# A change to a kernel

A Trainium2 kernel in Tile. Each change is traced through the code before it is run; then its result is given, and at the end why.

## The inputs

From the reference program:

~~~python
kernel_name = 'mk_adaln_ffn_d1_seqx_r2_f89b1b'
~~~

The reference program's inputs, by name, type and shape:

~~~text
x: float32 [8, 1024, 512]
cond_512: float32 [8, 256]
L0_cond_weight: float32 [512, 512]
L0_cond_bias: float32 [512]
L0_cond_affine_w: float32 [512, 256]
L0_cond_affine_b: float32 [512]
L0_ffn_router_w: float32 [64, 512]
L0_ffn_e_bias: float32 [64]
L0_ffn_gate_w: float32 [64, 512, 256]
L0_ffn_up_w: float32 [64, 512, 256]
L0_ffn_down_w: float32 [64, 256, 512]
L0_ffn_sh_gate_w: float32 [512, 1024]
L0_ffn_sh_up_w: float32 [512, 1024]
L0_ffn_sh_down_w: float32 [1024, 512]
~~~

## The kernel

This version passes the check below.

~~~python
from collections import deque
from contextlib import ExitStack
import concourse.bass as bass
import concourse.tile as tile
from concourse import mybir
from concourse._compat import with_exitstack
from concourse.masks import make_identity
F32 = mybir.dt.float32
F32R = mybir.dt.float32r
BF16 = mybir.dt.bfloat16
I32 = mybir.dt.int32
AF = mybir.ActivationFunctionType
ALU = mybir.AluOpType
AX = mybir.AxisListType
SYNC = mybir.DependencyInfo(mybir.DependencyClass.Sync, mybir.DependencyReason.DATA)
P = 128
C = 512
NB8 = 8
TOK = 8192
NG = 16
E = 64
H = 256
HS = 1024
CAP = TOK
SLOTS = 4
T_ALL = 576
T_STATIC = 528
BLOCK = 8
AHEAD = 3
@with_exitstack
def kernel_body(
    ctx: ExitStack,
    tc: tile.TileContext,
    x: bass.AP,
    cond_w: bass.AP,
    weight: bass.AP,
    bias: bass.AP,
    affine_w: bass.AP,
    affine_b: bass.AP,
    router_w: bass.AP,
    e_bias: bass.AP,
    gate_w: bass.AP,
    up_w: bass.AP,
    down_w: bass.AP,
    sh_gate_w: bass.AP,
    sh_up_w: bass.AP,
    sh_down_w: bass.AP,
    out: bass.AP,
):
    nc = tc.nc
    xf = x.rearrange("b l c -> (b l) c")
    EN = mybir.EngineType
    ordered = ExitStack()
    ordered.enter_context(tc.manual_schedule(engines={EN.PE, EN.Activation, EN.DVE, EN.SP}))
    dram = ctx.enter_context(tc.tile_pool(name="dram", bufs=1, space=bass.MemoryType.DRAM))
    wd = dram.tile([E, P, 6144], F32, name="wd")
    yd = dram.tile([TOK + P, C], F32, name="yd")
    tab = dram.tile([E * CAP + P, 2], I32, name="tab")
    const = ctx.enter_context(tc.tile_pool(name="const", bufs=1))
    psum = ctx.enter_context(tc.tile_pool(name="psum", bufs=1, space=bass.MemoryType.PSUM))
    def ps_gu(name):
        return psum.tile([P, 512], F32, tag="gu", bufs=2, name=name)
    def ps_dn(name):
        return psum.tile([P, 512], F32, tag="dn", bufs=4, name=name)
    def ps_tr(name):
        return psum.tile([P, 512], F32, tag="tr", bufs=1, name=name)
    def ps_rt(name):
        return psum.tile([P, 512], F32, tag="rt", bufs=1, name=name)
    idf = const.tile([P, P], F32, name="idf")
    make_identity(nc, idf)
    ones_bf = const.tile([P, P], BF16, name="ones_bf")
    nc.gpsimd.memset(ones_bf, 1.0)
    tri_bf = const.tile([P, P], BF16, name="tri_bf")
    nc.gpsimd.affine_select(
        tri_bf, ones_bf, pattern=[[1, P]], compare_op=ALU.is_gt, fill=0.0, base=0, channel_multiplier=-1
    )
    jmask = const.tile([P, 8, 8], F32, name="jmask")
    nc.gpsimd.memset(jmask, 0.0)
    for j in range(1, 8):
        nc.gpsimd.memset(jmask[:, j, 0:j], 1.0)
    base = const.tile([P, E], F32, name="base")
    base0 = const.tile([P, E], F32, name="base0")
    ebias = const.tile([P, E], F32, name="ebias")
    vals = const.tile([P, NG * 32, 2], I32, name="vals")
    posi = const.tile([P, NG * 32], I32, name="posi")
    low = const.tile([E, E], F32, name="low")
    onesf = const.tile([E, E], F32, name="onesf")
    nc.gpsimd.memset(onesf, 1.0)
    nc.gpsimd.affine_select(
        low, onesf, pattern=[[-1, E]], compare_op=ALU.is_gt, fill=0.0, base=0, channel_multiplier=1
    )
    eid64 = const.tile([E, 1], F32, name="eid64")
    nc.gpsimd.iota(eid64, pattern=[[0, 1]], base=-64 * 64, channel_multiplier=64, allow_small_or_imprecise_dtypes=True)
    wsp = ctx.enter_context(ExitStack())
    rpool = wsp.enter_context(tc.tile_pool(name="rpool", bufs=1))
    wpool = wsp.enter_context(tc.tile_pool(name="wpool", bufs=1))
    shp = wsp.enter_context(tc.tile_pool(name="shp", bufs=1))
    apool = wsp.enter_context(tc.tile_pool(name="apool", bufs=1))
    shw = {}
    def sh_load(j):
        gu = shp.tile([P, 2, 2, 512], F32R, name=f"shgu_{j}")
        for k, w_ in ((0, sh_gate_w), (1, sh_up_w)):
            rg = wpool.tile([P, 512], F32, tag="raw", bufs=3, name=f"shrg_{j}_{k}")
            nc.sync.dma_start(
                rg.rearrange("p (c f) -> p c f", c=4), w_[:, j * P : j * P + P].rearrange("(c p) f -> p c f", p=P)
            )
            nc.scalar.copy(gu[:, k, 0], rg)
            nc.vector.tensor_tensor(gu[:, k, 1], rg, gu[:, k, 0].bitcast(F32), ALU.subtract)
        rd = wpool.tile([P, 512], F32, tag="raw", bufs=3, name=f"shrd_{j}")
        nc.sync.dma_start(rd, sh_down_w[j * P : j * P + P, :])
        dn = shp.tile([P, 2, 512], F32R, name=f"shdn_{j}")
        nc.scalar.copy(dn[:, 0], rd)
        nc.vector.tensor_tensor(dn[:, 1], rd, dn[:, 0].bitcast(F32), ALU.subtract)
        shw[j] = (gu, dn)
    wth = apool.tile([P, 4, C], F32R, name="wth")
    wtl = apool.tile([P, 4, C], F32R, name="wtl")
    st = apool.tile([P, 4, NB8], F32, name="st")
    dt_ = apool.tile([P, 4, NB8], F32, name="dt_")
    bia = apool.tile([P, 4], F32, name="bia")
    rwt = apool.tile([P, 4, E], F32, name="rwt")
    xr = {}
    def x_load(g):
        xr[g] = []
        for t in range(4):
            v = apool.tile([P, C], F32, tag="xy", bufs=4, name=f"xr_{g}_{t}")
            r = g * 512 + t * P
            nc.sync.dma_start(v, xf[r : r + P, :])
            xr[g].append(v)
    aw = []
    for q in range(2):
        a_ = apool.tile([P, 2, 256], F32, tag="io", bufs=4, name=f"aw_{q}")
        nc.sync.dma_start(a_, affine_w[q * 256 : q * 256 + 256, :].rearrange("(q p) d -> p q d", p=P))
        aw.append(a_)
    cw = apool.tile([NB8, 256], F32, tag="sg", name="cw")
    nc.sync.dma_start(cw, cond_w)
    ab = apool.tile([P, 4], F32, name="ab")
    nc.sync.dma_start(ab, affine_b.rearrange("(q p) -> p q", p=P))
    wr = []
    for q in range(4):
        a_ = apool.tile([P, C], F32, tag="yh", bufs=4, name=f"wr_{q}")
        nc.sync.dma_start(a_, weight[q * P : q * P + P, :])
        wr.append(a_)
    x_load(0)
    nc.sync.dma_start(bia, bias.rearrange("(q p) -> p q", p=P))
    rw = apool.tile([E, C], F32, tag="y1", name="rw")
    nc.sync.dma_start(rw, router_w)
    nc.sync.dma_start(ebias, e_bias.rearrange("(o e) -> o e", o=1).to_broadcast((P, E)))
    awt = [apool.tile([P, C], F32, tag="io", bufs=4, name=f"awt_{d}") for d in range(2)]
    cwt = apool.tile([P, 2, NB8], F32, name="cwt")
    for d in range(2):
        pt = ps_gu(f"pawt_{d}")
        for q in range(4):
            nc.tensor.transpose(pt[:, q * P : q * P + P], aw[q // 2][:, q % 2, d * P : d * P + P], idf)
        nc.scalar.copy(awt[d], pt)
        pc = ps_rt(f"pcwt_{d}")
        nc.tensor.transpose(pc[:, :NB8], cw[:, d * P : d * P + P], idf[:NB8, :NB8])
        nc.vector.tensor_copy(cwt[:, d, :], pc[:, :NB8])
    pst = ps_rt("pst")
    for q in range(4):
        for d in range(2):
            nc.tensor.matmul(
                pst[:, q * NB8 : q * NB8 + NB8], awt[d][:, q * P : q * P + P], cwt[:, d, :], start=d == 0, stop=d == 1
            )
    for q in range(4):
        nc.vector.tensor_scalar(
            st[:, q, :], pst[:, q * NB8 : q * NB8 + NB8], 1.0 / 16.0, ab[:, q : q + 1], ALU.mult, ALU.add
        )
    s2 = apool.tile([P, 4, NB8], F32, name="s2")
    nc.vector.tensor_tensor(s2, st, st, ALU.mult)
    wt2 = [apool.tile([P, C], F32, tag="yl", bufs=4, name=f"wt2_{cc}") for cc in range(4)]
    for cc in range(4):
        pt = ps_dn(f"pwt_{cc}")
        for q in range(4):
            nc.tensor.transpose(pt[:, q * P : q * P + P], wr[q][:, cc * P : cc * P + P], idf)
        nc.scalar.copy(wth[:, cc, :], pt)
        nc.vector.tensor_tensor(wtl[:, cc, :], pt, wth[:, cc, :].bitcast(F32), ALU.subtract)
        nc.scalar.activation(wt2[cc], pt, AF.Square)
    xh = [None] * 4
    xl = [None] * 4
    def xt(g, cc):
        b = g // 2
        pt = ps_tr(f"xt_{g}_{cc}")
        for t in range(4):
            nc.tensor.transpose(pt[:, t * P : t * P + P], xr[g][t][:, cc * P : cc * P + P], idf)
        h_ = apool.tile([P, 512], F32R, tag="xh", bufs=4, name=f"xh_{g}_{cc}")
        l_ = apool.tile([P, 512], F32R, tag="xl", bufs=4, name=f"xl_{g}_{cc}")
        s = st[:, cc, b : b + 1]
        nc.scalar.activation(h_, pt, AF.Copy, scale=s)
        nc.vector.scalar_tensor_tensor(l_, pt, s, h_.bitcast(F32), ALU.mult, ALU.subtract)
        xh[cc], xl[cc] = h_, l_
    for cc in range(4):
        xt(0, cc)
    pd = ps_rt("pd")
    for q in range(4):
        for cc in range(4):
            nc.tensor.matmul(
                pd[:, q * NB8 : q * NB8 + NB8], wt2[cc][:, q * P : q * P + P], s2[:, cc, :], start=cc == 0, stop=cc == 3
            )
    dv = apool.tile([P, 32], F32, name="dv")
    nc.vector.tensor_scalar(dv, pd[:, :32], 1e-8, None, ALU.add)
    dq = apool.tile([P, 32], F32, name="dq")
    nc.scalar.activation(dq, dv, AF.Sqrt)
    d0 = apool.tile([P, 32], F32, name="d0")
    nc.vector.reciprocal(d0, dq)
    d1 = apool.tile([P, 32], F32, name="d1")
    nc.vector.tensor_tensor(d1, d0, d0, ALU.mult)
    nc.vector.tensor_tensor(d1, d1, dv, ALU.mult)
    nc.vector.tensor_scalar(d1, d1, -0.5, 1.5, ALU.mult, ALU.add)
    nc.vector.tensor_tensor(dt_.rearrange("p q b -> p (q b)"), d0, d1, ALU.mult)
    pr = ps_rt("pr")
    for cc in range(4):
        nc.tensor.transpose(pr[:, cc * E : cc * E + E], rw[:, cc * P : cc * P + P], idf[:E, :E])
    nc.vector.tensor_copy(rwt.rearrange("p c e -> p (c e)"), pr[:, : 4 * E])
    unit_raw = {}
    def unit_load(u):
        e, k = divmod(u, 6)
        raw = wpool.tile([P, 512], F32, tag="raw", bufs=3, name=f"raw_{u}")
        if k < 4:
            nc.sync.dma_start(raw[:, 0:H], gate_w[e, k * P : k * P + P, :])
            nc.sync.dma_start(raw[:, H : 2 * H], up_w[e, k * P : k * P + P, :])
        else:
            nc.sync.dma_start(raw, down_w[e, (k - 4) * P : (k - 4) * P + P, :])
        unit_raw[u] = raw
    def unit_split(u):
        raw = unit_raw.pop(u)
        sp_ = wpool.tile([P, 2, 512], F32R, tag="split", bufs=3, name=f"split_{u}")
        nc.scalar.copy(sp_[:, 0, :], raw)
        nc.vector.tensor_tensor(sp_[:, 1, :], raw, sp_[:, 0, :].bitcast(F32), ALU.subtract)
        return sp_
    n_units = 6 * E
    ustate = {"load": 0, "split": 0, "store": None, "acc": 0.0}
    def unit_step():
        if ustate["split"] >= n_units and ustate["store"] is None:
            return
        if ustate["store"] is not None:
            u, sp_ = ustate["store"]
            e, k = divmod(u, 6)
            nc.sync.dma_start(wd[e, :, k * 1024 : k * 1024 + 1024], sp_.rearrange("p b f -> p (b f)").bitcast(F32))
            ustate["store"] = None
        if ustate["split"] < ustate["load"]:
            u = ustate["split"]
            ustate["store"] = (u, unit_split(u))
            ustate["split"] += 1
        while ustate["load"] < min(n_units, ustate["split"] + 3):
            unit_load(ustate["load"])
            ustate["load"] += 1
    routing = deque()
    rate = [0.0]
    def advance():
        if routing:
            try:
                next(routing[0])
            except StopIteration:
                routing.popleft()
    def fill(n=1):
        for _ in range(n):
            advance()
        ustate["acc"] += rate[0]
        while ustate["acc"] >= 1.0:
            ustate["acc"] -= 1.0
            unit_step()
    scatters = []
    def route(g, lg):
        sc = rpool.tile([P, 256], F32, tag="sc", name=f"sc_{g}")
        nc.scalar.activation(sc, lg[:, :256], AF.Sigmoid)
        sb = rpool.tile([P, 256], F32, tag="r1", name=f"sb_{g}")
        nc.vector.tensor_tensor(
            sb.rearrange("p (t e) -> p t e", t=4),
            sc.rearrange("p (t e) -> p t e", t=4),
            ebias.unsqueeze(1).to_broadcast((P, 4, E)),
            ALU.add,
        )
        yield
        v = sb.rearrange("p (g i) -> p g i", i=8)
        h1 = rpool.tile([P, 32, 4], F32, tag="r2", name=f"h1_{g}")
        l1 = rpool.tile([P, 32, 4], F32, tag="r3", name=f"l1_{g}")
        nc.vector.tensor_tensor(h1, v[:, :, 0:4], v[:, :, 4:8], ALU.max)
        nc.vector.tensor_tensor(l1, v[:, :, 0:4], v[:, :, 4:8], ALU.min)
        h2 = rpool.tile([P, 32, 2], F32, tag="h2", name=f"h2_{g}")
        m2 = rpool.tile([P, 32, 2], F32, tag="m2", name=f"m2_{g}")
        l2 = rpool.tile([P, 32, 2], F32, tag="l2", name=f"l2_{g}")
        nc.vector.tensor_tensor(h2, h1[:, :, 0:2], h1[:, :, 2:4], ALU.max)
        nc.vector.tensor_tensor(m2, h1[:, :, 0:2], h1[:, :, 2:4], ALU.min)
        nc.vector.tensor_tensor(l2, l1[:, :, 0:2], l1[:, :, 2:4], ALU.max)
        nc.vector.tensor_tensor(l2, l2, m2, ALU.max)
        yield
        h3 = rpool.tile([P, 32, 1], F32, tag="h3", name=f"h3_{g}")
        m3 = rpool.tile([P, 32, 1], F32, tag="m3", name=f"m3_{g}")
        l3 = rpool.tile([P, 32, 1], F32, tag="l3", name=f"l3_{g}")
        nc.vector.tensor_tensor(h3, h2[:, :, 0:1], h2[:, :, 1:2], ALU.max)
        nc.vector.tensor_tensor(m3, h2[:, :, 0:1], h2[:, :, 1:2], ALU.min)
        nc.vector.tensor_tensor(l3, l2[:, :, 0:1], l2[:, :, 1:2], ALU.max)
        nc.vector.tensor_tensor(l3, l3, m3, ALU.max)
        gs = rpool.tile([P, 4, 8], F32, tag="gs", name=f"gs_{g}")
        nc.vector.tensor_tensor(gs.rearrange("p t i -> p (t i)"), h3.rearrange("p g o -> p (g o)"), l3.rearrange("p g o -> p (g o)"), ALU.add)
        yield
        gi = gs.unsqueeze(2).to_broadcast((P, 4, 8, 8))
        gj = gs.unsqueeze(3).to_broadcast((P, 4, 8, 8))
        gt = rpool.tile([P, 4, 8, 8], F32, tag="r2", name=f"gt_{g}")
        ge = rpool.tile([P, 4, 8, 8], F32, tag="r3", name=f"ge_{g}")
        nc.vector.tensor_tensor(gt, gi, gj, ALU.is_gt)
        nc.vector.tensor_tensor(ge, gi, gj, ALU.is_ge)
        yield
        nc.vector.tensor_tensor(
            ge.rearrange("p t j i -> p t (j i)"),
            ge.rearrange("p t j i -> p t (j i)"),
            jmask.rearrange("p j i -> p (j i)").unsqueeze(1).to_broadcast((P, 4, 64)),
            ALU.mult,
        )
        nc.vector.tensor_tensor(
            gt.rearrange("p t j i -> p (t j i)"), gt.rearrange("p t j i -> p (t j i)"), ge.rearrange("p t j i -> p (t j i)"), ALU.max
        )
        yield
        cnt = rpool.tile([P, 32], F32, tag="cnt", name=f"cnt_{g}")
        nc.vector.tensor_reduce(cnt, gt.rearrange("p t j i -> p (t j) i"), AX.X, ALU.add)
        pen = rpool.tile([P, 32], F32, tag="pen", name=f"pen_{g}")
        nc.vector.tensor_scalar(pen, cnt, 3.5, -1.0e30, ALU.is_gt, ALU.mult)
        msk = rpool.tile([P, 256], F32, tag="r3", name=f"msk_{g}")
        nc.vector.tensor_tensor(
            msk.rearrange("p (g i) -> p g i", i=8), v, pen.unsqueeze(2).to_broadcast((P, 32, 8)), ALU.add
        )
        yield
        mx = rpool.tile([P, 32], F32, tag="mx", name=f"mx_{g}")
        mr = rpool.tile([P, 256], F32, tag="r2", name=f"mr_{g}")
        for t in range(4):
            nc.vector.max(mx[:, t * 8 : t * 8 + 8], msk[:, t * E : t * E + E])
            if t == 1:
                yield
        for t in range(4):
            nc.vector.match_replace(mr[:, t * E : t * E + E], mx[:, t * 8 : t * 8 + 8], msk[:, t * E : t * E + E], -3.0e38)
            if t % 2 == 1:
                yield
        sel = rpool.tile([P, 256], BF16, tag="sel", name=f"sel_{g}")
        nc.vector.tensor_tensor(sel, mr, msk, ALU.is_lt)
        yield
        yield
        rk = ps_rt(f"rk_{g}")
        for t in range(4):
            for s in range(t + 1):
                nc.tensor.matmul(
                    rk[:, t * E : t * E + E],
                    tri_bf if s == t else ones_bf,
                    sel[:, s * E : s * E + E],
                    start=s == 0,
                    stop=s == t,
                )
        for s in range(4):
            nc.tensor.matmul(rk[:, 256 : 256 + E], ones_bf, sel[:, s * E : s * E + E], start=s == 0, stop=s == 3)
        yield
        pos = rpool.tile([P, 256], F32, tag="r1", name=f"pos_{g}")
        nc.vector.tensor_tensor(
            pos.rearrange("p (t e) -> p t e", t=4),
            rk[:, :256].rearrange("p (t e) -> p t e", t=4),
            base.unsqueeze(1).to_broadcast((P, 4, E)),
            ALU.add,
        )
        nc.vector.tensor_tensor(base, rk[:, 256 : 256 + E], base, ALU.add)
        nc.vector.tensor_tensor(pos, pos, sel, ALU.mult)
        yield
        p8 = rpool.tile([P, 32], F32, tag="p8", name=f"p8_{g}")
        for t in range(4):
            nc.vector.max(p8[:, t * 8 : t * 8 + 8], pos[:, t * E : t * E + E])
            if t == 1:
                yield
        nc.vector.tensor_scalar(posi[:, g * 32 : g * 32 + 32], p8, -1.0, None, ALU.add)
        w8 = rpool.tile([P, 32], F32, tag="w8", name=f"w8_{g}")
        jk = rpool.tile([P, E], F32, tag="jk", name=f"jk_{g}")
        for t in range(4):
            for k in range(8):
                i = t * 8 + k
                nc.vector.scalar_tensor_tensor(
                    jk, pos[:, t * E : t * E + E], p8[:, i : i + 1], sc[:, t * E : t * E + E], ALU.is_equal, ALU.mult, accum_out=w8[:, i : i + 1]
                )
                if k % 4 == 3:
                    yield
        den = rpool.tile([P, 4], F32, tag="den", name=f"den_{g}")
        nc.vector.tensor_reduce(den, w8.rearrange("p (t k) -> p t k", t=4), AX.X, ALU.add)
        nc.vector.tensor_scalar(den, den, 1e-20, None, ALU.add)
        nc.vector.reciprocal(den, den)
        nc.vector.tensor_tensor(
            vals[:, g * 32 : g * 32 + 32, 1].bitcast(F32).rearrange("p (t k) -> p t k", t=4),
            w8.rearrange("p (t k) -> p t k", t=4),
            den.unsqueeze(2).to_broadcast((P, 4, 8)),
            ALU.mult,
        )
        for i in range(g * 32, g * 32 + 32):
            d = nc.gpsimd.indirect_dma_start(
                tab[:, :], bass.IndirectOffsetOnAxis(ap=posi[:, i : i + 1], axis=0), vals[:, i, :], None
            )
            if scatters:
                tc.declare_no_dep(d.ins, group="tab", reason="every position is written once")
            tc.add_to_no_dep_group("tab", d.ins)
            scatters.append(d.ins)
    def cond(g):
        yts, yhs, yls = [], [], []
        b = g // 2
        for oc in range(4):
            p_ = ps_gu(f"cond_{g}_{oc}")
            n = 0
            for a_, b_ in ((wth, xh), (wtl, xh), (wth, xl)):
                for cc in range(4):
                    nc.tensor.matmul(p_, a_[:, cc, oc * P : oc * P + P], b_[cc], start=n == 0, stop=n == 11)
                    n += 1
            y1 = apool.tile([P, 512], F32, tag="y1", name=f"y1_{g}_{oc}")
            nc.scalar.activation(y1, p_, AF.Identity, bias=bia[:, oc : oc + 1], scale=dt_[:, oc, b : b + 1])
            yt = apool.tile([P, 512], F32, tag="xy", bufs=4, name=f"yt_{g}_{oc}")
            nc.vector.tensor_scalar(yt, y1, 256.0, -256.0, ALU.min, ALU.max)
            yh = apool.tile([P, 512], F32R, tag="yh", bufs=4, name=f"yh_{g}_{oc}")
            yl = apool.tile([P, 512], F32R, tag="yl", bufs=4, name=f"yl_{g}_{oc}")
            nc.scalar.copy(yh, yt)
            nc.vector.tensor_tensor(yl, yt, yh.bitcast(F32), ALU.subtract)
            yts.append(yt)
            yhs.append(yh)
            yls.append(yl)
            fill()
        return yts, yhs, yls
    def rows(g, t, yts, lg):
        pt = ps_tr(f"yr_{g}_{t}")
        for oc in range(4):
            nc.tensor.transpose(pt[:, oc * P : oc * P + P], yts[oc][:, t * P : t * P + P], idf)
        for oc in range(4):
            nc.tensor.matmul(
                lg[:, t * E : t * E + E], yts[oc][:, t * P : t * P + P], rwt[:, oc, :], start=oc == 0, stop=oc == 3
            )
        yr = apool.tile([P, 512], F32, tag="io", bufs=4, name=f"yr_{g}_{t}")
        nc.scalar.copy(yr, pt)
        r = g * 512 + t * P
        nc.sync.dma_start(yd[r : r + P, :], yr)
    def gu_half(g, j, half, yh, yl):
        gu = shw[j][0]
        p_ = ps_gu(f"gu_{g}_{j}_{half}")
        n = 0
        for b_, m_ in ((0, yh), (1, yh), (0, yl)):
            for cc in range(4):
                nc.tensor.matmul(p_, gu[:, half, b_, cc * P : cc * P + P], m_[cc], start=n == 0, stop=n == 11)
                n += 1
        return p_
    def hidden(g, j, pg, pu):
        sg = apool.tile([P, 512], F32, tag="sg", name=f"sg_{g}_{j}")
        nc.scalar.activation(sg, pg, AF.Silu)
        nc.vector.tensor_tensor(sg, sg, pu, ALU.mult)
        hh = apool.tile([P, 512], F32R, tag="hh", bufs=2, name=f"hh_{g}_{j}")
        hl = apool.tile([P, 512], F32R, tag="hl", bufs=2, name=f"hl_{g}_{j}")
        nc.scalar.copy(hh, sg)
        nc.vector.tensor_tensor(hl, sg, hh.bitcast(F32), ALU.subtract)
        return hh, hl
    def sh_down(j, pd_, hh, hl):
        dn = shw[j][1]
        for t in range(4):
            for n, (a_, b_) in enumerate(((hh, 0), (hh, 1), (hl, 0))):
                nc.tensor.matmul(
                    pd_[t], a_[:, t * P : t * P + P], dn[:, b_, :], start=j == 0 and n == 0, stop=j == 7 and n == 2
                )
    def shared_out(g, pd_):
        for t in range(4):
            r = g * 512 + t * P
            xb = apool.tile([P, 512], F32, tag="io", bufs=4, name=f"xb_{g}_{t}")
            nc.sync.dma_start(xb, xf[r : r + P, :])
            nc.vector.tensor_tensor(xb, pd_[t], xb, ALU.add)
            nc.sync.dma_start(out[r : r + P, :], xb)
    iot = apool.tile([P, E], I32, name="iot")
    nc.gpsimd.iota(iot, pattern=[[CAP, E]], base=1, channel_multiplier=0)
    nc.vector.tensor_copy(base, iot)
    nc.vector.tensor_copy(base0, iot)
    tokid = apool.tile([P, NG * 4, 8], I32, tag="hh", bufs=2, name="tokid")
    nc.gpsimd.iota(tokid, pattern=[[P, NG * 4], [0, 8]], base=0, channel_multiplier=1)
    nc.vector.tensor_copy(vals[:, :, 0], tokid.rearrange("p a k -> p (a k)"))
    zrow = apool.tile([P, C], F32, tag="sg", name="zrow")
    nc.vector.memset(zrow, 0.0)
    padrow = apool.tile([P, P, 2], I32, tag="hh", bufs=2, name="padrow")
    nc.vector.memset(padrow, 0)
    padid = apool.tile([P, P], I32, tag="hl", bufs=2, name="padid")
    nc.gpsimd.iota(padid, pattern=[[1, P]], base=TOK, channel_multiplier=0)
    nc.vector.tensor_copy(padrow[:, :, 0], padid)
    for j in range(8):
        sh_load(j)
    nc.sync.dma_start(yd[TOK : TOK + P, :], zrow)
    nc.sync.dma_start(out[TOK : TOK + P, :], zrow)
    nc.sync.dma_start(
        tab[0 : E * CAP, :].rearrange("(p a j) s -> p a (j s)", p=P, j=P),
        padrow.rearrange("p j s -> p (j s)").unsqueeze(1).to_broadcast((P, 32, 2 * P)),
    )
    nc.sync.dma_start(
        tab[E * CAP :, :].rearrange("(o j) s -> o (j s)", o=1), padrow[0:1].rearrange("p j s -> p (j s)")
    )
    ys = cond(0)
    rate[0] = 1.22
    for g in range(NG):
        yts, yhs, yls = ys
        lg = ps_rt(f"lg_{g}")
        pd_ = None
        hs = None
        for j in range(8):
            pg = gu_half(g, j, 0, yhs, yls)
            if j < 2:
                rows(g, 2 * j, yts, lg)
            fill()
            pu = gu_half(g, j, 1, yhs, yls)
            if j < 2:
                rows(g, 2 * j + 1, yts, lg)
            if j == 1:
                routing.append(route(g, lg))
                if g + 1 < NG:
                    x_load(g + 1)
            if j > 0:
                if pd_ is None:
                    pd_ = [ps_dn(f"dn_{g}_{t}") for t in range(4)]
                sh_down(j - 1, pd_, *hs)
            hs = hidden(g, j, pg, pu)
            fill(2)
            if g + 1 < NG and 3 <= j < 7:
                xt(g + 1, j - 3)
        if g + 1 < NG:
            while routing:
                advance()
            ys = cond(g + 1)
        sh_down(7, pd_, *hs)
        shared_out(g, pd_)
    while routing:
        fill()
    while ustate["split"] < n_units or ustate["store"] is not None:
        unit_step()
    wsp.close()
    mainp = ctx.enter_context(tc.tile_pool(name="mainp", bufs=1))
    met = mainp.tile([1, 4, T_ALL], I32, name="met")
    metp = mainp.tile([1, T_ALL], I32, name="metp")
    ntot = mainp.tile([1, 1], I32, name="ntot")
    with tc.tile_pool(name="mpool", bufs=1) as mp:
        def mt(shape, name, dt=F32):
            return mp.tile(shape, dt, name=name)
        irow = mt([E, T_ALL], "irow")
        nc.gpsimd.iota(irow, pattern=[[1, T_ALL]], base=0, channel_multiplier=0, allow_small_or_imprecise_dtypes=True)
        cf = mt([P, E], "cf")
        nc.vector.tensor_tensor(cf, base, base0, ALU.subtract)
        ci = mt([P, E], "ci", I32)
        nc.vector.tensor_scalar(ci, cf, float(P - 1), None, ALU.add)
        cs = mt([P, E], "cs", I32)
        nc.vector.tensor_scalar(cs, ci, 7, None, ALU.arith_shift_right)
        nt = mt([P, E], "nt")
        nc.vector.tensor_copy(nt, cs)
        total = mt([P, 1], "total")
        nc.vector.tensor_reduce(total, nt, AX.X, ALU.add)
        nc.vector.tensor_copy(ntot, total[0:1])
        ntr = nt[0:E, :]
        pc = ps_tr("pntc")
        nc.tensor.transpose(pc[0:E, :P], nt, idf)
        ntc = mt([E, 1], "ntc")
        nc.vector.tensor_copy(ntc, pc[0:E, 0:1])
        ne = mt([E, E], "ne")
        m_ = mt([E, 1], "m_")
        nc.vector.tensor_scalar(ne, ntr, 0.5, None, ALU.is_gt)
        nc.vector.tensor_reduce(m_, ne, AX.X, ALU.add)
        c1 = mt([E, E], "c1")
        nc.vector.tensor_scalar(c1, ntr, ntc, None, ALU.is_gt)
        c2 = mt([E, E], "c2")
        nc.vector.scalar_tensor_tensor(c2, ntr, ntc, low, ALU.is_equal, ALU.mult)
        nc.vector.tensor_tensor(c1, c1, c2, ALU.add)
        rk = mt([E, 1], "rk")
        nc.vector.tensor_reduce(rk, c1, AX.X, ALU.add)
        up_ = mt([E, 1], "up_")
        nc.vector.tensor_scalar(up_, rk, 2.0, None, ALU.mult)
        dn_ = mt([E, 1], "dn_")
        nc.vector.tensor_scalar(dn_, m_, 2.0, -1.0, ALU.mult, ALU.add)
        nc.vector.tensor_tensor(dn_, dn_, up_, ALU.subtract)
        pz = mt([E, 1], "pz")
        nc.vector.tensor_tensor(pz, up_, dn_, ALU.min)
        dg = mt([E, E], "dg")
        nc.vector.tensor_scalar(dg, idf[0:E, 0:E], pz, None, ALU.mult)
        pp = ps_rt("ppos")
        nc.tensor.matmul(pp[0:E, 0:E], onesf, dg, start=True, stop=True)
        sta = mt([E, 1], "sta")
        nc.vector.scalar_tensor_tensor(c2, pp[0:E, 0:E], pz, ntr, ALU.is_lt, ALU.mult, accum_out=sta)
        end = mt([E, 1], "end")
        nc.vector.tensor_tensor(end, sta, ntc, ALU.add)
        nz = mt([E, 1], "nz")
        nc.vector.tensor_scalar(nz, ntc, 0.5, None, ALU.is_gt)
        pzi = mt([E, 1], "pzi", I32)
        nc.vector.tensor_copy(pzi, pz)
        nc.vector.tensor_scalar(pzi, pzi, SLOTS - 1, None, ALU.bitwise_and)
        cols = mt([E, 4], "cols")
        nc.vector.tensor_tensor(cols[:, 0:1], eid64, sta, ALU.subtract)
        nc.vector.tensor_scalar(cols[:, 1:2], eid64, 1.0 / 64.0, 64.0, ALU.mult, ALU.add)
        nc.vector.tensor_copy(cols[:, 2:3], pzi)
        nc.vector.memset(cols[:, 3:4], 1.0)
        ind = mt([E, T_ALL], "ind")
        nc.vector.tensor_scalar(ind, irow, sta, None, ALU.is_ge)
        nc.vector.scalar_tensor_tensor(ind, irow, end, ind, ALU.is_lt, ALU.mult)
        fst = mt([E, T_ALL], "fst")
        nc.vector.tensor_scalar(fst, irow, sta, nz, ALU.is_equal, ALU.mult)
        iv = mt([1, T_ALL], "iv")
        for a0, a1 in ((0, 512), (512, T_ALL)):
            n = a1 - a0
            pv = ps_gu(f"pv_{a0}")
            nc.tensor.matmul(pv[0:1, :n], cols[:, 3:4], ind[:, a0:a1], start=True, stop=True)
            nc.vector.tensor_tensor(iv[:, a0:a1], pv[0:1, :n], irow[0:1, a0:a1], ALU.mult)
            po_ = ps_gu(f"pof_{a0}")
            nc.tensor.matmul(po_[0:1, :n], cols[:, 0:1], ind[:, a0:a1], start=True, stop=True)
            nc.vector.tensor_tensor(iv[:, a0:a1], po_[0:1, :n], iv[:, a0:a1], ALU.add)
            nc.vector.tensor_scalar(met[:, 0, a0:a1], iv[:, a0:a1], float(E * CAP // P), float(P), ALU.add, ALU.mult)
            pe = ps_dn(f"pe_{a0}")
            nc.tensor.matmul(pe[0:1, :n], cols[:, 1:2], ind[:, a0:a1], start=True, stop=True)
            nc.scalar.copy(met[:, 1, a0:a1], pe[0:1, :n])
            pl = ps_dn(f"pl_{a0}")
            nc.tensor.matmul(pl[0:1, :n], cols[:, 2:3], ind[:, a0:a1], start=True, stop=True)
            nc.scalar.copy(met[:, 2, a0:a1], pl[0:1, :n])
            nc.vector.tensor_copy(metp[:, a0:a1], pl[0:1, :n])
            pf = ps_dn(f"pf_{a0}")
            nc.tensor.matmul(pf[0:1, :n], cols[:, 3:4], fst[:, a0:a1], start=True, stop=True)
            nc.scalar.copy(met[:, 3, a0:a1], pf[0:1, :n])
    wsl = mainp.tile([P, SLOTS, 6144], F32R, name="wsl")
    first_idx = [True]
    def routed(t0, t1, tag, relax):
        s_ = {}
        done = {}
        def wload(i):
            e = nc.sync.value_load(met[0:1, 1, i : i + 1], min_val=0, max_val=E - 1)
            s = nc.sync.value_load(met[0:1, 2, i : i + 1], min_val=0, max_val=SLOTS - 1)
            f = nc.sync.value_load(met[0:1, 3, i : i + 1], min_val=0, max_val=1)
            d = nc.sync.dma_start(
                wsl[:, bass.ds(s, 1), :].bitcast(F32), wd[bass.ds(e, 1)].rearrange("o p f -> p o f"), cond=f
            )
            s_[i]["w"] = d.ins
            if relax:
                keep = []
                if i - SLOTS >= t0:
                    tc.add_manual_dep(d.ins, done[i - SLOTS].name, SYNC, reason="slot is free")
                    keep = [done[i - SLOTS]]
                if done:
                    tc.declare_no_dep(d.ins, group=tag + "m", keep=keep, reason="another slot")
                if i > t0:
                    tc.declare_no_dep(d.ins, group=tag + "w", reason="another slot")
                tc.add_to_no_dep_group(tag + "w", d.ins)
        def gather(i):
            off = nc.sync.value_load(met[0:1, 0, i : i + 1], min_val=0, max_val=E * CAP)
            ix = mainp.tile([P, 2], I32, tag="ix", bufs=8, name=f"ix_{i}")
            d = nc.sync.dma_start(ix, tab[bass.ds(off, P), :])
            if first_idx[0]:
                first_idx[0] = False
                for sc_ in scatters:
                    tc.add_manual_dep(d.ins, sc_.name, SYNC, reason="positions are written")
            xg = mainp.tile([P, C], F32, tag="xg", bufs=AHEAD + 1, name=f"xg_{i}")
            nc.gpsimd.indirect_dma_start(xg, None, yd[:, :], bass.IndirectOffsetOnAxis(ap=ix[:, 0:1], axis=0))
            s_[i] = {"ix": ix, "xg": xg}
        def turn(i):
            xg = s_[i]["xg"]
            pt = ps_tr(f"pt_{i}")
            for c in range(4):
                nc.tensor.transpose(pt[:, c * P : c * P + P], xg[:, c * P : c * P + P], idf)
            h_ = mainp.tile([P, 512], F32R, tag="gxh", bufs=2, name=f"gxh_{i}")
            l_ = mainp.tile([P, 512], F32R, tag="gxl", bufs=2, name=f"gxl_{i}")
            nc.scalar.copy(h_, pt)
            nc.vector.tensor_tensor(l_, pt, h_.bitcast(F32), ALU.subtract)
            s_[i]["x"] = (h_, l_)
        def up(i):
            h_, l_ = s_[i]["x"]
            sl = nc.tensor.value_load(metp[0:1, i : i + 1], min_val=0, max_val=SLOTS - 1)
            s_[i]["sl"] = sl
            mms = s_[i]["mm"] = []
            p_ = ps_gu(f"pg_{i}")
            n = 0
            for a_, b_ in ((h_, 0), (h_, 1), (l_, 0)):
                for c in range(4):
                    o = c * 1024 + b_ * 512
                    mms.append(
                        nc.tensor.matmul(
                            p_,
                            a_[:, c * P : c * P + P],
                            wsl[:, bass.ds(sl, 1), o : o + 512].rearrange("p o f -> p (o f)"),
                            start=n == 0,
                            stop=n == 11,
                        ).ins
                    )
                    n += 1
            sg = mainp.tile([P, H], F32, tag="gsg", bufs=2, name=f"gsg_{i}")
            nc.scalar.activation(sg, p_[:, 0:H], AF.Silu)
            hf = mainp.tile([P, H], F32, tag="ghf", bufs=2, name=f"ghf_{i}")
            nc.vector.tensor_tensor(hf, sg, p_[:, H : 2 * H], ALU.mult)
            s_[i]["h"] = hf
        def turn_h(i):
            hf = s_[i]["h"]
            pt = ps_rt(f"ph_{i}")
            for c in range(2):
                nc.tensor.transpose(pt[:, c * P : c * P + P], hf[:, c * P : c * P + P], idf)
            h_ = mainp.tile([P, H], F32R, tag="ghh", bufs=2, name=f"ghh_{i}")
            l_ = mainp.tile([P, H], F32R, tag="ghl", bufs=2, name=f"ghl_{i}")
            nc.scalar.copy(h_, pt[:, :H])
            nc.vector.tensor_tensor(l_, pt[:, :H], h_.bitcast(F32), ALU.subtract)
            s_[i]["hs"] = (h_, l_)
        def down(i):
            h_, l_ = s_[i]["hs"]
            sl = s_[i]["sl"]
            mms = s_[i]["mm"]
            p_ = ps_dn(f"po_{i}")
            n = 0
            for a_, b_ in ((h_, 0), (h_, 1), (l_, 0)):
                for c in range(2):
                    o = 4096 + c * 1024 + b_ * 512
                    mms.append(
                        nc.tensor.matmul(
                            p_,
                            a_[:, c * P : c * P + P],
                            wsl[:, bass.ds(sl, 1), o : o + 512].rearrange("p o f -> p (o f)"),
                            start=n == 0,
                            stop=n == 5,
                        ).ins
                    )
                    n += 1
            if relax:
                for q, m in enumerate(mms):
                    tc.add_to_no_dep_group(tag + "m", m)
                    if q == 0:
                        tc.add_manual_dep(m, s_[i]["w"].name, SYNC, reason="weights")
                    tc.declare_no_dep(m, group=tag + "w", keep=[s_[i]["w"]] if q == 0 else [], reason="another slot")
                done[i] = mms[-1]
            ix = s_[i]["ix"]
            o_ = mainp.tile([P, C], F32, tag="go", bufs=3, name=f"go_{i}")
            nc.scalar.activation(o_, p_, AF.Copy, scale=ix[:, 1:2].bitcast(F32))
            nc.gpsimd.indirect_dma_start(
                out[:, :], bass.IndirectOffsetOnAxis(ap=ix[:, 0:1], axis=0), o_, None, compute_op=ALU.add
            )
        for i in range(t0 - AHEAD, t1 + 1):
            if t0 <= i + AHEAD < t1:
                gather(i + AHEAD)
            if t0 <= i + SLOTS - 2 < t1:
                wload(i + SLOTS - 2)
            if i == t0 - 1:
                turn(t0)
            if t0 <= i < t1:
                up(i)
                if i + 1 < t1:
                    turn(i + 1)
            if t0 <= i - 1:
                down(i - 1)
            if t0 <= i < t1:
                turn_h(i)
    ordered.close()
    ctx.enter_context(tc.manual_schedule())
    routed(0, T_STATIC, "r", True)
    n_tiles = nc.values_load(ntot[0:1, 0:1], min_val=0, max_val=T_ALL)
    with ExitStack() as nest:
        for t in range(T_STATIC, T_ALL, BLOCK):
            nest.enter_context(tc.If(n_tiles > t))
            routed(t, t + BLOCK, f"b{t}", False)
_INS = [
    "x",
    "cond_512",
    "L0_cond_weight",
    "L0_cond_bias",
    "L0_cond_affine_w",
    "L0_cond_affine_b",
    "L0_ffn_router_w",
    "L0_ffn_e_bias",
    "L0_ffn_gate_w",
    "L0_ffn_up_w",
    "L0_ffn_down_w",
    "L0_ffn_sh_gate_w",
    "L0_ffn_sh_up_w",
    "L0_ffn_sh_down_w",
]
def kernel(**inputs):
    import numpy as _np
    import concourse.bacc as _bacc
    import concourse.tile as _tile
    from concourse import mybir as _mybir
    from concourse.bass_utils import run_bass_kernel_spmd as _run
    nc = _bacc.Bacc("TRN2", target_bir_lowering=False, num_devices=1)
    arrays, args = {}, []
    for name in _INS:
        a = _np.ascontiguousarray(inputs[name])
        arrays[f"in_{name}_dram"] = a
        args.append(nc.dram_tensor(f"in_{name}_dram", a.shape, _mybir.dt.from_np(a.dtype), kind="ExternalInput").ap())
    args.append(nc.dram_tensor("out_0_dram", (TOK + P, C), F32, kind="ExternalOutput").ap())
    with _tile.TileContext(nc) as tc:
        kernel_body(tc, *args)
    r = _run(nc, [arrays], core_ids=[0])
    return r.results[0]["out_0_dram"][:TOK].reshape(inputs["x"].shape)
~~~

## The check

Each version is built for the chip and then run in the instruction-level simulator with its race detector on. The run must end, and the outputs must be finite and agree with the reference within bounds. A version can fail by a data race, a semaphore race, a deadlock, NaN or inf, wrong values, a read of memory that it has not written, or a refusal by the build. The simulator fills memory that was never written with NaN and refuses most reads of bytes that still belong to an earlier tile. Tile gives a tile its slot at its first write; tiles of one tag take their slots in the order in which the code first writes them, while other ready work may be reordered; a deadlock over slots is found when the kernel is built.

## Change 1, to the kernel above

~~~diff
--- before.py
+++ after.py
@@ -22,11 +22,11 @@
 H = 256
 HS = 1024
 CAP = TOK
-SLOTS = 4
+SLOTS = 6
 T_ALL = 576
 T_STATIC = 528
 BLOCK = 8
-AHEAD = 3
+AHEAD = 5
 @with_exitstack
 def kernel_body(
     ctx: ExitStack,
@@ -128,7 +128,7 @@
             xr[g].append(v)
     aw = []
     for q in range(2):
-        a_ = apool.tile([P, 2, 256], F32, tag="io", bufs=4, name=f"aw_{q}")
+        a_ = apool.tile([P, 2, 256], F32, tag="xb", bufs=3, name=f"aw_{q}")
         nc.sync.dma_start(a_, affine_w[q * 256 : q * 256 + 256, :].rearrange("(q p) d -> p q d", p=P))
         aw.append(a_)
     cw = apool.tile([NB8, 256], F32, tag="sg", name="cw")
@@ -142,10 +142,10 @@
         wr.append(a_)
     x_load(0)
     nc.sync.dma_start(bia, bias.rearrange("(q p) -> p q", p=P))
-    rw = apool.tile([E, C], F32, tag="y1", name="rw")
+    rw = apool.tile([E, C], F32, tag="xl", bufs=4, name="rw")
     nc.sync.dma_start(rw, router_w)
     nc.sync.dma_start(ebias, e_bias.rearrange("(o e) -> o e", o=1).to_broadcast((P, E)))
-    awt = [apool.tile([P, C], F32, tag="io", bufs=4, name=f"awt_{d}") for d in range(2)]
+    awt = [apool.tile([P, C], F32, tag="xb", bufs=3, name=f"awt_{d}") for d in range(2)]
     cwt = apool.tile([P, 2, NB8], F32, name="cwt")
     for d in range(2):
         pt = ps_gu(f"pawt_{d}")
@@ -401,10 +401,9 @@
                 for cc in range(4):
                     nc.tensor.matmul(p_, a_[:, cc, oc * P : oc * P + P], b_[cc], start=n == 0, stop=n == 11)
                     n += 1
-            y1 = apool.tile([P, 512], F32, tag="y1", name=f"y1_{g}_{oc}")
-            nc.scalar.activation(y1, p_, AF.Identity, bias=bia[:, oc : oc + 1], scale=dt_[:, oc, b : b + 1])
             yt = apool.tile([P, 512], F32, tag="xy", bufs=4, name=f"yt_{g}_{oc}")
-            nc.vector.tensor_scalar(yt, y1, 256.0, -256.0, ALU.min, ALU.max)
+            nc.scalar.activation(yt, p_, AF.Identity, bias=bia[:, oc : oc + 1], scale=dt_[:, oc, b : b + 1])
+            nc.vector.tensor_scalar(yt, yt, 256.0, -256.0, ALU.min, ALU.max)
             yh = apool.tile([P, 512], F32R, tag="yh", bufs=4, name=f"yh_{g}_{oc}")
             yl = apool.tile([P, 512], F32R, tag="yl", bufs=4, name=f"yl_{g}_{oc}")
             nc.scalar.copy(yh, yt)
@@ -412,7 +411,8 @@
             yts.append(yt)
             yhs.append(yh)
             yls.append(yl)
-            fill()
+            if oc < 3:
+                fill()
         return yts, yhs, yls
     def rows(g, t, yts, lg):
         pt = ps_tr(f"yr_{g}_{t}")
@@ -422,7 +422,7 @@
             nc.tensor.matmul(
                 lg[:, t * E : t * E + E], yts[oc][:, t * P : t * P + P], rwt[:, oc, :], start=oc == 0, stop=oc == 3
             )
-        yr = apool.tile([P, 512], F32, tag="io", bufs=4, name=f"yr_{g}_{t}")
+        yr = apool.tile([P, 512], F32, tag="yr", bufs=2, name=f"yr_{g}_{t}")
         nc.scalar.copy(yr, pt)
         r = g * 512 + t * P
         nc.sync.dma_start(yd[r : r + P, :], yr)
@@ -451,13 +451,20 @@
                 nc.tensor.matmul(
                     pd_[t], a_[:, t * P : t * P + P], dn[:, b_, :], start=j == 0 and n == 0, stop=j == 7 and n == 2
                 )
+    xbs = {}
+    def xb_load(g, t):
+        r = g * 512 + t * P
+        xb = apool.tile([P, 512], F32, tag="xb", bufs=3, name=f"xb_{g}_{t}")
+        nc.sync.dma_start(xb, xf[r : r + P, :])
+        xbs[g, t] = xb
     def shared_out(g, pd_):
         for t in range(4):
             r = g * 512 + t * P
-            xb = apool.tile([P, 512], F32, tag="io", bufs=4, name=f"xb_{g}_{t}")
-            nc.sync.dma_start(xb, xf[r : r + P, :])
+            xb = xbs.pop((g, t))
             nc.vector.tensor_tensor(xb, pd_[t], xb, ALU.add)
             nc.sync.dma_start(out[r : r + P, :], xb)
+            if t == 0:
+                xb_load(g, 3)
     iot = apool.tile([P, E], I32, name="iot")
     nc.gpsimd.iota(iot, pattern=[[CAP, E]], base=1, channel_multiplier=0)
     nc.vector.tensor_copy(base, iot)
@@ -507,6 +514,9 @@
                     pd_ = [ps_dn(f"dn_{g}_{t}") for t in range(4)]
                 sh_down(j - 1, pd_, *hs)
             hs = hidden(g, j, pg, pu)
+            if j == 5:
+                for t in range(3):
+                    xb_load(g, t)
             fill(2)
             if g + 1 < NG and 3 <= j < 7:
                 xt(g + 1, j - 3)
@@ -521,10 +531,10 @@
     while ustate["split"] < n_units or ustate["store"] is not None:
         unit_step()
     wsp.close()
-    mainp = ctx.enter_context(tc.tile_pool(name="mainp", bufs=1))
-    met = mainp.tile([1, 4, T_ALL], I32, name="met")
-    metp = mainp.tile([1, T_ALL], I32, name="metp")
-    ntot = mainp.tile([1, 1], I32, name="ntot")
+    metpool = ctx.enter_context(tc.tile_pool(name="metpool", bufs=1))
+    met = metpool.tile([1, 4, T_ALL], I32, name="met")
+    metp = metpool.tile([1, T_ALL], I32, name="metp")
+    ntot = metpool.tile([1, 1], I32, name="ntot")
     with tc.tile_pool(name="mpool", bufs=1) as mp:
         def mt(shape, name, dt=F32):
             return mp.tile(shape, dt, name=name)
@@ -574,13 +584,15 @@
         nc.vector.tensor_tensor(end, sta, ntc, ALU.add)
         nz = mt([E, 1], "nz")
         nc.vector.tensor_scalar(nz, ntc, 0.5, None, ALU.is_gt)
-        pzi = mt([E, 1], "pzi", I32)
-        nc.vector.tensor_copy(pzi, pz)
-        nc.vector.tensor_scalar(pzi, pzi, SLOTS - 1, None, ALU.bitwise_and)
+        pq = mt([E, 1], "pq", I32)
+        nc.vector.tensor_scalar(pq, pz, 43.0, None, ALU.mult)
+        nc.vector.tensor_scalar(pq, pq, 8, None, ALU.arith_shift_right)
+        slot = mt([E, 1], "slot")
+        nc.vector.scalar_tensor_tensor(slot, pq, float(-SLOTS), pz, ALU.mult, ALU.add)
         cols = mt([E, 4], "cols")
         nc.vector.tensor_tensor(cols[:, 0:1], eid64, sta, ALU.subtract)
         nc.vector.tensor_scalar(cols[:, 1:2], eid64, 1.0 / 64.0, 64.0, ALU.mult, ALU.add)
-        nc.vector.tensor_copy(cols[:, 2:3], pzi)
+        nc.vector.tensor_copy(cols[:, 2:3], slot)
         nc.vector.memset(cols[:, 3:4], 1.0)
         ind = mt([E, T_ALL], "ind")
         nc.vector.tensor_scalar(ind, irow, sta, None, ALU.is_ge)
@@ -607,6 +619,7 @@
             pf = ps_dn(f"pf_{a0}")
             nc.tensor.matmul(pf[0:1, :n], cols[:, 3:4], fst[:, a0:a1], start=True, stop=True)
             nc.scalar.copy(met[:, 3, a0:a1], pf[0:1, :n])
+    mainp = ctx.enter_context(tc.tile_pool(name="mainp", bufs=1))
     wsl = mainp.tile([P, SLOTS, 6144], F32R, name="wsl")
     first_idx = [True]
     def routed(t0, t1, tag, relax):
~~~

### Trace

1. Hunks in order.
- `SLOTS` 4→6 and `AHEAD` 3→5: sizes `wsl`, the `xg` buffers, and the wload and gather distances.
- `aw`, `awt`: tag `io` (4 bufs) to tag `xb` (3 bufs).
- `rw`: tag `y1` (1 buf) to tag `xl` (4 bufs), shared with `xl_{g}_{cc}`.
- `cond`: `y1` is gone; the activation writes `yt`, which is clamped in place. The last `fill()` of each cond is dropped.
- `yr`: tag `yr`, 2 bufs.
- `xb_load` runs at j == 5 for t = 0..2, and inside `shared_out` for t = 3.
- `met`, `metp`, `ntot` go to `metpool`; `mainp` opens after `mpool` closes.
- The slot number becomes pz mod 6 through `pq` and `slot`.

2. Space in the tail, per partition. `wsl` is 6·6144·4 = 147456. `xg` 6·2048 = 12288; `gxh` and `gxl` 8192; `gsg`, `ghf`, `ghh`, `ghl` 8192; `go` 6144; `ix` about 256. `mainp` totals 182528. `const` is about 8736 and `metpool` 9216 + 2304 + 32 = 11552. The sum is 202816, against about 208 KiB usable per the Trainium skill's SBUF page. It fits with about 10 KB left. In the first phase `io` (8192) and `y1` (2048) go, `xb` (6144) and `yr` (4096) come: net zero.

3. Tag `xb`, first trips. Writes in order: aw_0, aw_1, awt_0, awt_1. awt_0 takes the third slot. awt_1 needs aw_0's slot, whose last reader is the d = 1 transpose. `nc.scalar.copy(awt[d], pt)` for d = 1 reads those same transposes' result, so it is behind them anyway. Closed. Later xb_0_0..2 need awt_0, awt_1 and aw_1 free; all are read before the main loop. xb_g_3 follows `nc.sync.dma_start(out[r : r + P, :], xb)` for t = 0, which releases xb_g_0. Closed.

4. Tag `xl`, first trips. Is there room for `rw`? The tag has four slots. First writes in code order: `nc.sync.dma_start(rw, router_w)`, then in `xt(0, cc)` the line `nc.vector.scalar_tensor_tensor(l_, pt, s, h_.bitcast(F32), ALU.mult, ALU.subtract)` for cc = 0, 1, 2, 3. That is five tiles: rw, xl_0_0, xl_0_1, xl_0_2, xl_0_3. The fifth must take a released slot.
The other tiles xl_0_0..2 are read only in `cond(0)`, which also reads xl_0_3, so they cannot free first. Only rw's slot can serve.

5. When is rw released? Its last readers are `nc.tensor.transpose(pr[:, cc * E : cc * E + E], rw[:, cc * P : cc * P + P], idf[:E, :E])`, printed after `for cc in range(4): xt(0, cc)`. So the DVE write of xl_0_3 waits for the PE transposes into pr. Can those run while DVE stands still?
pr comes from `ps_rt`, `bufs=1`. The previous rt tile is pd, so pr's first write needs pd released. pd's only reader is `nc.vector.tensor_scalar(dv, pd[:, :32], 1e-8, None, ALU.add)` on DVE, printed after `xt(0, 3)`.

6. Is DVE kept in code order there? `ordered.enter_context(tc.manual_schedule(engines={EN.PE, EN.Activation, EN.DVE, EN.SP}))` covers this region, until `ordered.close()` just before `routed`. The name and the engine set indicate that these four engines keep the written order; the body of manual_schedule is not printed. If so, a stalled xl_0_3 write holds everything written behind it on DVE.
The cycle: xl_0_3 (DVE) → release of rw → pr transposes (PE) → release of pd → dv read (DVE, behind xl_0_3). It is closed. If DVE could be reordered, dv could go ahead and break the loop, since s2, wt2 and pd do not need xl_0_3.

7. Did the earlier placement avoid it? With `tag="y1"`, the second tile of the tag was y1_0_0 in `cond(0)`, printed after the pr transposes and their copy to `rwt`. No wait on later work existed there. The new tag moves the second user ahead of rw's last read.

8. `cond`. yt's slots in `xy` come from xr; xt reads all four xr tiles before cond, so the activation may write. The clamp reads and writes the same yt on DVE with the same access pattern at the same start, after the ACT write that Tile orders; both operands are SBUF. Closed. The dropped fill only changes pacing: `while routing: advance()` drains routes before each later cond, and the tail loop drains the units.

9. Slot arithmetic: pz·43 shifted right by 8. pz = 5: 215→0; 6: 258→1; 59: 2537→9; 60: 2580→10; 63: 2709→10. All equal pz // 6, so slot = pz mod 6. Products are below 2^24, and exact as fp32. Empty experts may have other pz, but their `ind` rows are zero.

10. `routed`, SLOTS = 6, AHEAD = 5. At i = -5 gather(0); at i = -4 wload(0), and s_[0] exists. At i = 2, wload(6) needs done[0], set by down(0) at i = 1. At i = 100, wload(104) needs done[98], set at i = 99. At i = 523, wload(527) needs done[521], set at i = 522. Live ix spans i-1..i+5, seven of 8; live xg i+1..i+5, five of 6. Expert k−6's last tile is at most i−6, so `done[i - SLOTS]` covers the reused slot. Closed.

11. `metpool` tiles are written while `mpool` is open and read later under the same names. `mainp` reuses the closed space, with releases tracked by Tile. No fault there.

12. Weighing: only step 5's cycle stands. It sits in the preamble, before any group runs, and does not depend on data. It rests on the ordered engine set holding DVE's written order. Forecast: the build will find a slot deadlock on tag `xl`, with xl_0_3 waiting on rw's release.

Verdict before the run: it deadlocks (chance of passing: 8 in 100).

### Result

The version deadlocked.

~~~text
DeadlockException: Deadlock detected!
Tile shrg_1_0_314 (needed by I-315, InstDMACopy from kernel.py::104) is waiting for a slot of tag 'raw' of pool 'wpool' (bufs=3); all of that tag's slots are held by shrd_0_308, shrg_0_0_300, shrg_0_1_304.
Tile pr_279 (needed by I-280, InstMatmult from kernel.py::212) is waiting for a slot of tag 'rt' of pool 'psum' (bufs=1); all of that tag's slots are held by pd_251.
Tile xl_0_3_248 (needed by I-250, InstTensorScalarPtr from kernel.py::189) is waiting for a slot of tag 'xl' of pool 'apool' (bufs=4); all of that tag's slots are held by rw_140, xl_0_0_221, xl_0_1_230, xl_0_2_239.
If the tiles on a line above must be live at the same time, raise bufs= for their tag or give some of them another tag.
  line 786, in kernel: with _tile.TileContext(nc) as tc:
~~~

## Trying a fix

Step 5 found it: the `xl` line is its xl_0_3_248, short of a slot while rw_140 holds one; the `rt` line is pr_279 waiting on pd_251. The `raw` line is SP work queued behind. `rw` needs a tag whose next claimants come after its last transpose.

~~~diff
--- before.py
+++ after.py
@@ -143,5 +143,5 @@
     x_load(0)
     nc.sync.dma_start(bia, bias.rearrange("(q p) -> p q", p=P))
-    rw = apool.tile([E, C], F32, tag="xl", bufs=4, name="rw")
+    rw = apool.tile([E, C], F32, tag="hl", bufs=2, name="rw")
     nc.sync.dma_start(rw, router_w)
     nc.sync.dma_start(ebias, e_bias.rearrange("(o e) -> o e", o=1).to_broadcast((P, E)))
~~~

Tag `hl` gives `rw` a free slot at once and leaves four slots for xl_0_0 to xl_0_3. `padid` takes its second slot, and hl_0_0 comes after the `pr` transposes, so no wait points forward. Both shapes need 2048 bytes per partition, so space is unchanged. Tags `xb` and `yr` close on recount. The remaining risk is a fault hidden in `routed` with six slots, or in the new pool order; the recounted distances make it modest. Chance of passing: 86 in 100.

The patched version passed the check.

The run confirms that `rw` in tag `hl` breaks the cycle, and that the six slots and the new pool order pass together; no run tested those hunks alone, and the patched version was not run on a chip. The patch cures the fault and adds no needless order. It gives up no part of the change: `y1` stays gone and `hl` needs no more space. No other place needs mending.

## Why change 1 failed

A tile whose tag has every slot held waits for a release, and with engines in written order that release must not depend, directly or through other engines, on an instruction behind the waiting one on the same engine. The rule comes from the message and the code. Before the change, `rw` had tag `y1`, whose next tile `y1_0_0` came in `cond(0)`, after the `pr` transposes and the copy into `rwt`.

On a chip. The build stops while the instructions are being ordered, so no program exists and nothing reaches a chip.

The trace in hindsight. The forecast was right. Steps 4 to 6 decided it, and they hold. Step 6 rested on the unprinted body of `manual_schedule`, inferred from its name and engine set; the deadlock fits its reading that DVE keeps written order, since otherwise `dv` could go ahead and free `pd`. The patched version passes with the rest of the change kept, so the questions over `xb`, the in-place clamp, the modulo-6 slots and the reordered pools end without a fault in this check.

To carry over. When a tile moves to another pool tag in code whose engines keep written order, list that tag's next first writes and find the one that needs its slot. Then follow what the tile's last read itself waits for, such as a slot of a single-buffer PSUM tag, and check that nothing on that path stands behind the slot's next writer on the writer's own engine.
